# A change to a kernel

A Trainium2 kernel in Tile. Each change is traced through the code before it is run; then its result is given, and at the end why.

## The inputs

From the reference program:

~~~python
kernel_name = 'mk_seq_preln_d4_jaxref_r8_f74b08'
~~~

The reference program's inputs, by name, type and shape:

~~~text
L0_attn_hidden_states: float32 [8, 512, 128]
L0_attn_Wq: float32 [128, 128]
L0_attn_bq: float32 [128]
L0_attn_Wk: float32 [128, 128]
L0_attn_bk: float32 [128]
L0_attn_Wv: float32 [128, 128]
L0_attn_bv: float32 [128]
L0_attn_Wo: float32 [128, 128]
L0_attn_bo: float32 [128]
L0_ffn_w_gate: float32 [352, 128]
L0_ffn_w_up: float32 [352, 128]
L0_ffn_w_down: float32 [128, 352]
L1_attn_Wq: float32 [128, 128]
L1_attn_Aq: float32 [128, 8]
L1_attn_Bq: float32 [8, 128]
L1_attn_Wk: float32 [128, 128]
L1_attn_Ak: float32 [128, 8]
L1_attn_Bk: float32 [8, 128]
L1_attn_Wv: float32 [128, 128]
L1_attn_Av: float32 [128, 8]
L1_attn_Bv: float32 [8, 128]
L1_attn_Wp: float32 [128, 128]
L1_ffn_w1_w: float32 [512, 128]
L1_ffn_w1_s: float32 [512]
L1_ffn_w2_w: float32 [512, 128]
L1_ffn_w2_s: float32 [512]
L1_ffn_h1_w: float32 [512, 512]
L1_ffn_h1_s: float32 [512]
L1_ffn_h2_w: float32 [512, 512]
L1_ffn_h2_s: float32 [512]
L1_ffn_w3_w: float32 [128, 512]
L1_ffn_w3_s: float32 [128]
L2_attn_W_qkv: float32 [384, 128]
L2_ffn_W_r: float32 [128, 128]
L2_ffn_W_k: float32 [128, 128]
L2_ffn_W_v: float32 [128, 128]
L2_ffn_mu_r: float32 [128]
L2_ffn_mu_k: float32 [128]
L3_attn_W_in: float32 [512, 128]
L3_attn_conv_w: float32 [256, 1, 4]
L3_attn_conv_b: float32 [256]
L3_attn_W_x: float32 [32, 256]
L3_attn_B_log: float32 [256, 16]
L3_attn_W_out: float32 [128, 256]
L3_attn_ln_g: float32 [128]
L3_attn_ln_b: float32 [128]
L3_ffn_W_Q: float32 [128, 128]
L3_ffn_W_K: float32 [128, 128]
L3_ffn_W_O: float32 [128, 128]
L3_ffn_W_inv: float32 [128, 128]
L3_ffn_V_fwd: float32 [8, 128, 64]
L3_ffn_W_fwd: float32 [8, 128, 64]
L3_ffn_U_fwd: float32 [8, 128, 64]
L3_ffn_b_fwd: float32 [8, 128]
L3_ffn_V_inv: float32 [8, 128, 64]
L3_ffn_W_inv_exp: float32 [8, 128, 64]
L3_ffn_U_inv: float32 [8, 128, 64]
L3_ffn_b_inv: float32 [8, 128]
L3_ffn_router_w1: float32 [128, 128]
L3_ffn_router_b1: float32 [128]
L3_ffn_router_w2: float32 [8, 128]
L3_ffn_router_b2: float32 [8]
L3_ffn_alpha_bi: float32 []
L3_ffn_expert_bias: float32 [8]
~~~

## The kernel

This version passes the check below. Parts that the changes do not touch are left out, as marked.

~~~python
import math
from contextlib import ExitStack
import concourse.bass as bass
import concourse.tile as tile
from concourse import mybir
from concourse._compat import with_exitstack
from concourse.masks import make_causal_mask, make_identity
F32 = mybir.dt.float32
BF16 = mybir.dt.bfloat16
U32 = mybir.dt.uint32
F32R = mybir.dt.float32r
ENG = mybir.EngineType
ENGINES = {ENG.PE, ENG.Activation, ENG.DVE, ENG.Pool, ENG.SP}
# ... lines 14 to 17 left out
P = 128
B, T, D = 8, 512, 128
NT = T // P
# ... lines 21 to 23 left out
MROW = 31
CROW = 8
R1, R2 = 62, 64
I_FFN = 352
NBLK_I = I_FFN // 16
KCH = ((0, 128), (128, 128), (256, 96))
# ... lines 30 to 37 stand in the diff
    for k in ap.shape[1:]:
        n *= k
    return n
class Engine:
    def __init__(self, plan, key, engine):
        self._plan, self._key, self._engine = plan, key, engine
    def __getattr__(self, op):
        emit = getattr(self._engine, op)
        def call(*args, **kw):
            self._plan.enter(self._key, op, args, kw)
            return emit(*args, **kw)
        return call
class Pieces:
    def __init__(self, plan, tiles):
        self.plan, self.free = plan, list(tiles)
    def ready(self, n):
        if len(self.free) < n:
            return None
        return sorted(self.plan.idle(t) for t in self.free)[n - 1] if n else 0.0
    def take(self):
        t = min(self.free, key=self.plan.idle)
        self.free.remove(t)
        return t
    def give(self, *ts):
        self.free.extend(ts)
class Banks:
    def __init__(self, plan, pairs):
        self.plan, self.pairs = plan, pairs
        self.free = [[True, True] for _ in pairs]
# ... lines 67 to 69 left out
    def options(self):
        out = [(sum(f), self.plan.idle(self._bank(i, h)), i, h) for i, f in enumerate(self.free) for h in range(2) if f[h]]
        return sorted(out)
    def ready(self, n):
        o = self.options()
        return sorted(x[1] for x in o)[n - 1] if len(o) >= n else None
    def pair_ready(self, n):
        o = sorted(self.plan.idle(self.pairs[i]) for i, f in enumerate(self.free) if all(f))
# ... lines 78 to 88 stand in the diff
        return bank
    def take_pair(self):
        i = min((i for i, f in enumerate(self.free) if all(f)), key=lambda i: self.plan.idle(self.pairs[i]))
        self.free[i] = [False, False]
        self.where[id(self.pairs[i])] = (i, None, self.pairs[i])
        return self.pairs[i]
    def give(self, *ts):
        for t in ts:
            i, h, _ = self.where.pop(id(t))
            if h is None:
                self.free[i] = [True, True]
            else:
                self.free[i][h] = True
class Plan:
    TABLES = {AF.Exp: "exp", AF.Tanh: "exp", AF.Gelu: "gelu"}
# ... lines 104 to 113 stand in the diff
            first = (ap.offset % 1024) // 512
            return [(name, h) for h in range(first, 2 if _free(ap) > 512 else first + 1)]
        return [name]
    def idle(self, ap):
# ... lines 118 to 183 stand in the diff
                self.tiles[k] = (w, max(r, end))
# ... lines 185 to 226 stand in the diff
            if what == "pair":
                r = self.pools["bank"].pair_ready(n)
            elif what == "spare":
                r = 0.0 if len(self.pools["slot"].free) >= (n() if callable(n) else n) else None
            else:
                r = self.pools[what].ready(n)
# ... lines 233 to 239 stand in the diff
            first = None
            for s in self.streams:
                t = self.begins(s)
                if t is None:
                    continue
                if s[4] is None:
                    best = s
                    break
                key = s[4][0]
                lag = t - self.t[key]
                first = t if first is None else min(first, t)
            if best is None:
                ready = [(self.begins(s), s[1], i, s) for i, s in enumerate(self.streams)]
                ready = [r for r in ready if r[0] is not None]
                assert ready, [(s[0], s[4] and (s[4][0], s[4][2]), s[3] - self.done) for s in self.streams]
                first = min(r[0] for r in ready)
                best = min((r for r in ready if r[0] <= first + 0.15), key=lambda r: (r[1], r[0], r[2]))[3]
            self.cur = best[0]
            try:
                best[4] = next(best[2])
# ... lines 260 to 267 stand in the diff
    pe, act, dve = Engine(plan, PE, tc.nc.tensor), Engine(plan, ACT, tc.nc.scalar), Engine(plan, DVE, tc.nc.vector)
    pool, sp = Engine(plan, POOL, tc.nc.gpsimd), Engine(plan, SP, tc.nc.sync)
    fixed = ctx.enter_context(tc.tile_pool(name="fixed", bufs=1))
# ... lines 271 to 274 left out
    def const(shape, name, dtype=F32):
        return fixed.tile(shape, dtype, name=name, tag=name)
    slots = plan.pools["slot"] = Pieces(plan, [const([P, T], f"s{i}") for i in range(N_SLOTS)])
    banks = plan.pools["bank"] = Banks(
        plan, [psum.tile([P, 2, 512], F32, tag=f"pair{i}", name=f"pair{i}_") for i in range(4)]
    )
    idle_a = const([P, P], "idle_a", BF16)
    idle_b = const([P, T], "idle_b", BF16)
    opened = []
    def fill(n):
# ... lines 285 to 287 left out
        if o:
            _, _, i, h = max(o, key=lambda x: x[1])
# ... lines 290 to 299 left out
    plan.filler = fill
# ... lines 301 to 308 left out
    x_in = d["x"].rearrange("(b t p) d -> b p t d", b=B, p=P)
    x_out = out.rearrange("(b t p) d -> b p t d", b=B, p=P)
    xs = [const([P, NT, D], f"x{b}") for b in range(B)]
# ... lines 312 to 315 left out
    def load(engine, dst, pack, *fields):
        off = layout[pack][fields[0]][0]
        end = sum(layout[pack][fields[-1]])
        rows = d[pack].shape[0]
        engine.dma_start(out=dst[0:rows, 0 : end - off], in_=d[pack][:, off:end])
# ... lines 321 to 330 left out
    sp.dma_start(out=xs[0], in_=x_in[0])
# ... lines 332 to 334 left out
    rows_t = const([P, n_rows], "rows")
# ... lines 336 to 339 left out
    def moments(src, name, eps=1e-5):
# ... lines 341 to 350 left out
    def normalized(src, nm, engine, spare=0):
        yield need(DVE, src, slot=1, spare=spare)
# ... lines 353 to 360 left out
    def transposed(src, spare=0):
        yield need(PE, src, bank=1, slot=1, spare=spare)
        ps, dst = banks.take(), slots.take()
# ... lines 364 to 368 left out
    def normal_transposed(src, nm, engine, spare=0):
        xn = yield from normalized(src, nm, engine, spare)
# ... lines 371 to 373 left out
    def evacuate(dst, ps, scale=None):
        if plan.t[ACT] <= plan.t[DVE]:
            act.activation(dst, ps, AF.Copy if scale is None else AF.Identity, **({} if scale is None else {"scale": scale}))
        elif scale is None:
# ... lines 378 to 382 left out
    def add_to_x(b, ps):
        dve.tensor_tensor(xs[b], tokens(ps), xs[b], ALU.add)
    qs = [const([P, 4, T], f"q{i}", F32R) for i in range(3)]
    ks = [const([P, 4, T], f"k{i}", F32R) for i in range(3)]
    vas = [const([P, NT, 8, 3, 16], f"va{i}") for i in range(2)]
    spread = {(n, i): dram.tile([P, 4, T], F32R, tag=f"m{n}{i}", name=f"m{n}{i}") for n in "qk" for i in range(2)}
    layers = {}
# ... lines 390 to 396 stand in the diff
            at = 64 * j + row
            engine.dma_start(out=raw(dst[at : at + n]), in_=raw(src.unsqueeze(1).to_broadcast([n, 4, T])))
    def strip(va, tj, h):
        return va[:, tj, h // 2, h % 2 : h % 2 + 2, :].rearrange("p c v -> p (c v)")
# ... lines 401 to 409 stand in the diff
        for which, scale in (("q", 1.0 / math.sqrt(DH)), ("k", 1.0)):
            yield need(PE, xT, bank=1, slot=3)
            ps, f, hi, lo = banks.take(), slots.take(), slots.take(), slots.take()
            pe.matmul(ps, lhsT=L[f"w{which}"], rhs=xT, start=True, stop=True)
            if L[f"b{which}"] is None:
                act.mul(f, ps, scale)
            else:
                act.activation(f, ps, AF.Identity, bias=L[f"b{which}"], scale=scale)
# ... lines 418 to 421 left out
            yield need(SP, hi, lo)
            m = spread[which, place[e] % 2]
            for i, c in enumerate((hi, lo)):
                dst = m[:, i::2, :] if which == "q" else m[:, 2 * i : 2 * i + 2, :]
# ... lines 426 to 431 stand in the diff
            m, dst = spread[which, i // 2 % 2], bufs[i % 3]
            yield need(SP, m, when=lambda: e in prepared and (i < 3 or i - 3 in left))
            kind = (e // B, hb if e // B == 1 else 0)
            if which == "q" and rows_in[i % 3] != kind:
                rows_in[i % 3] = kind
                layers[e // B]["rows"](i % 3, hb)
            v = raw(m.rearrange("(x j y e) c t -> j (e c) x y t", x=2, j=2, y=4))
            for j in range(2):
                sp.dma_start(out=raw(dst[64 * j : 64 * j + 32]), in_=v[j][:, hb])
        arrived.add(i)
    def project_values(e):
        L, xT, va = layers[e // B], xTs.pop(e), vas[place[e] % 2]
        yield need(PE, xT, bank=1)
        psv = banks.take()
        for t in range(NT):
            pe.matmul(psv[:, t * D : (t + 1) * D], lhsT=xT[:, t * P : (t + 1) * P], rhs=L["wv"], start=True, stop=True)
        act.copy(va[:, :, :, 0:3:2, 0:DH], psv.rearrange("p (t x s e) -> p t x s e", t=NT, s=2, e=DH))
        banks.give(psv)
        slots.give(xT)
        if e >= B:
            return
        yield need(PE, va, bank=1, slot=1)
        psu, vs = banks.take(), slots.take()
        for tj in range(NT):
            for x in range(4):
                c = tj * P + 32 * x
                pe.matmul(
                    psu[32 * x : 32 * x + 32, 0:P], lhsT=w("l0a", "later")[:, c : c + 32],
                    rhs=va[:, tj, x // 2 : 8 : 2, x % 2 : x % 2 + 2, :].rearrange("p g c v -> p g (c v)"),
                    start=tj == 0, stop=tj == NT - 1, skip_group_check=True,
                )
        dve.tensor_tensor(
            vs.rearrange("p (g x c) -> p g x c", g=NG, x=4),
            psu[:, 0:P].rearrange("p (g c) -> p g c", g=NG).unsqueeze(2).to_broadcast([P, NG, 4, 32]),
            w("l0a", "own").rearrange("p (g x) -> p g x", g=NG).unsqueeze(3).to_broadcast([P, NG, 4, 32]), ALU.mult,
        )
        banks.give(psu)
        sums_of[e] = vs
    def shift(i):
        e, hb = ORDER[i // 2], i % 2
        kind = e // B
        causal, tri = kind < 2, kind == 1
        L, nm = layers[kind], f"a{i}"
        q, k = qs[i % 3], ks[i % 3]
        mx = small.tile([P, NT, 2, 4], F32, tag="mx", name=f"mx_{nm}", bufs=3)
        for ti in range(NT):
# ... lines 478 to 484 stand in the diff
                    for j in range(2):
                        rows = slice(64 * j, 64 * j + R1)
                        pe.matmul(
                            sc[:, j, gi, :], lhsT=q[rows, p0 + gi, ti * P : (ti + 1) * P],
                            rhs=k[rows, p0 + gi, 0:n], start=gi == 0, stop=not tri and gi == ng - 1,
                            skip_group_check=tri or ng > 1,
# ... lines 491 to 501 stand in the diff
                banks.give(pair)
        m2 = mx.rearrange("p t j x -> p t (j x)")
        if kind == 0:
# ... lines 505 to 507 left out
        yield need(PE, m2, bank=1, slot=2)
        ps, m0, m1 = banks.take(), slots.take(), slots.take()
# ... lines 510 to 515 left out
        yield need(SP, m1)
        for j in range(2):
            for c in range(2):
                at = 64 * j + R1 + c
                sp.dma_start(out=raw(q[at : at + 1]), in_=(m0, m1)[c][4 * j : 4 * j + 4])
        slots.give(m0, m1)
    contexts = {}
    def values(i):
        e, hb = ORDER[i // 2], i % 2
        kind, b = divmod(e, B)
        block, causal, tri = kind == 0, kind < 2, kind == 1
        L, va = layers[kind], vas[i // 2 % 2]
        q, k = qs[i % 3], ks[i % 3]
        if hb == 0:
            yield need(ACT, slot=1)
            contexts[e] = slots.take()
        vs = sums_of.get(e)
        def add(u, j, lhsT, rhs, i0, first, last):
            r = 32 * (2 * j + u)
            pe.matmul(av[r : r + 32, i0:T], lhsT=lhsT, rhs=rhs, start=first, stop=last, skip_group_check=True)
        def sums(s, tj, et):
            i0 = P * tj if causal else 0
            for u in range(2):
                for j in range(2):
                    add(
                        u, j, strip(va, tj, 8 * hb + 4 * j + 2 * u + s), et[2 * u + j][:, i0:T], i0,
                        s == 0 and tj == 0, not block and s == 1 and tj == NT - 1,
                    )
            slots.give(*et)
            if s == 0 and tj == 0:
                opened.append(av)
        av, last = None, None
        for s in range(2):
            for tj in range(NT):
# ... lines 550 to 556 stand in the diff
                        rows = slice(64 * j, 64 * j + R2)
                        pe.matmul(
                            ps[:, i0:T], lhsT=k[rows, p, tj * P : (tj + 1) * P], rhs=q[rows, p, i0:T],
                            start=True, stop=not tri, skip_group_check=tri,
# ... lines 561 to 570 stand in the diff
                        t = slots.take()
                        act.activation(t[:, i0:T], ps[:, i0:T], AF.Exp)
                        et.append(t)
                    banks.give(*pair)
                if av is None:
# ... lines 576 to 588 stand in the diff
                    pe.matmul(ps, lhsT=L["vkeys"][rows, n, :], rhs=q[rows, n, :], start=n == 0, stop=n == 3)
                act.activation(ev, ps, AF.Exp)
# ... lines 591 to 601 stand in the diff
                    for j in range(2):
                        h = 8 * hb + 4 * j + 2 * u + s
                        strip4 = v4[:, h // 2, 2 * (h % 2) : 2 * (h % 2) + 2, :].rearrange("p c v -> p (c v)")
                        add(u, j, strip4, evs[j], 0, False, s == 1)
            slots.give(*evs)
            if hb:
# ... lines 608 to 614 stand in the diff
        act.copy(cT, av)
        banks.give(av)
        yield need(PE, cT, bank=1)
        ps = banks.take()
# ... lines 619 to 623 left out
        rc = small.tile([P, NT, 8, 1], F32, tag="rc", name=f"rc_a{e}_{hb}", bufs=3)
        dve.reciprocal(rc, pv[:, :, :, DH : DH + 1])
        dve.tensor_tensor(
            cx.rearrange("p (t h e) -> p t h e", t=NT, h=NH)[:, :, 8 * hb : 8 * hb + 8, :], pv[:, :, :, 0:DH],
            rc.to_broadcast([P, NT, 8, DH]), ALU.mult,
        )
        banks.give(ps)
    def whole(e, cx):
        kind, b = divmod(e, B)
        wo = layers[kind]["wo"]
        if wo is None:
            yield need(POOL, cx)
            pool.tensor_tensor(xs[b], tokens(cx), xs[b], ALU.add)
            slots.give(cx)
            return
        cT = yield from transposed(cx)
        slots.give(cx)
        yield need(PE, cT, bank=1)
        ps = banks.take()
        for t in range(NT):
            pe.matmul(ps[:, t * D : (t + 1) * D], lhsT=cT[:, t * P : (t + 1) * P], rhs=wo, start=True, stop=True)
        slots.give(cT)
        yield need(DVE, ps)
        add_to_x(b, ps)
        banks.give(ps)
# ... lines 649 to 656 stand in the diff
            dve.tensor_copy(st[0:16].bitcast(F32R), st[0:16])
            act.dma_start(out=raw(r16[i]), in_=st[0:16])
            slots.give(st)
        stage = slots.take()
        dve.memset(stage[0:2], 1.0)
# ... lines 662 to 673 stand in the diff
    def block_rows(i, h):
        const_rows(sp, qs[i], 32, r16[0])
        const_rows(sp, ks[i], 32, r16[1])
    def causal_rows(i, h):
        const_rows(sp, qs[i], 32, r16[2])
        const_rows(sp, ks[i], 32, r16[3])
        for c in range(2):
            for j in range(2):
                sp.dma_start(
                    out=raw(ks[i][64 * j + 32 + c : 64 * j + 33 + c]),
                    in_=raw(al[c, 8 * j + 4 * h : 8 * j + 4 * h + 4, :]),
                )
    def full_rows(i, h):
        const_rows(sp, qs[i], 32, r16[4])
    def block_tables():
# ... lines 689 to 691 left out
        for n in ("bq", "bk"):
            bc = const([P, 1], f"{n}c")
# ... lines 694 to 696 left out
            biases.append(bc)
        bq = const([P, 1], "bqs")
        dve.tensor_scalar(bq, biases[0], 1.0 / math.sqrt(DH), None, ALU.mult)
        x_bias = const([P, D], "x_bias")
        vkeys = parts(shared, 4)
        layers[0] = dict(
            wq=w("l0a", "WqT"), wk=w("l0a", "WkT"), wv=w("l0a", "WvT"), wo=w("l0a", "WoT"), bq=bq, bk=biases[1],
            x_bias=x_bias, vkeys=vkeys, rows=block_rows, engine=pool,
# ... lines 705 to 712 stand in the diff
        yield need(DVE, bvc, slot=1)
        bvb = slots.take()[:, 0:P]
        dve.tensor_copy(bvb, bvc.to_broadcast([P, P]))
        yield need(PE, bvb, w("l0a", "WoT"), rows_t, bank=1)
        psb = banks.take()
        pe.matmul(psb[:, 0:D], lhsT=bvb, rhs=w("l0a", "WoT"), start=True, stop=True)
        dve.tensor_tensor(layers[0]["x_bias"], psb[:, 0:D], row("bo"), ALU.add)
        banks.give(psb)
    def block_keys():
        yield need(SP, slot=2)
        freed[0] = [wa]
        own, later = const([P, NH + 1], "own"), slots.take()
        freed[0].append(later)
# ... lines 726 to 746 stand in the diff
        load(sp, lw, "l1a", "WqT", "WkT", "WvT", "WpT")
        load(sp, lo, "lora", "Bq", "Aq", "Bk")
        load(sp, lo2, "lora", "Ak", "Bv", "Av")
        merged = {}
        for i, n in enumerate("qkv"):
            yield need(PE, lw, lo, lo2, bank=1)
            ps = banks.take()
            pe.matmul(ps[:, 0:D], lhsT=w("lora", f"B{n}"), rhs=w("lora", f"A{n}"), start=True, stop=True)
# ... lines 755 to 759 left out
        yield need(POOL, slot=2)
        st, st2 = slots.take(), slots.take()
        off = layout["l1a"]
        slope = const([NH, 1], "slope")
        for j in range(2):
            for p in range(8):
                h4, hm = 2 * (p // 4) + j, p % 4
                col = off["slope"][0] + h4
                sp.dma_start(
                    out=slope[8 * j + p : 8 * j + p + 1], in_=d["l1a"][32 * hm + CROW : 32 * hm + CROW + 1, col : col + 1]
# ... lines 770 to 772 left out
        sp.dma_start(out=ramp, in_=d["l1a"][CROW, col : col + T].partition_broadcast(NH))
# ... lines 774 to 778 left out
        sp.dma_start(out=raw(al[0]), in_=high)
        sp.dma_start(out=raw(al[1]), in_=ramp)
        n64 = T // 64
        for i, cuts in enumerate((((128, -64, 1, 0.0), (-65, 64, -1, 0.0)), ((-65, 64, -1, -BIG),))):
            yield need(POOL, st2)
# ... lines 784 to 793 left out
            sp.dma_start(out=raw(r16[2 + i]), in_=late)
        slots.give(st, st2)
        tri = const([P, 3, P], "tri", BF16)
        make_identity(tc.nc, tri[:, 0, :])
        make_causal_mask(tc.nc, tri[:, 1, :], -BIG)
        pool.memset(tri[:, 2, :], 0.0)
        pool.affine_select(
            out=tri[:, 2, :], in_=tri[:, 2, :], compare_op=ALU.is_ge, fill=-BIG, base=0, pattern=[[1, P]],
# ... lines 802 to 814 stand in the diff
        lw, wm = slots.take(), slots.take()
        load(sp, lw, "l2a", "WqkvT")
        pool.memset(wm[0:16], 0.0)
        sp.dma_start(out=raw(r16[4]), in_=wm[0:16])
        yield need(POOL, lw)
        qkv = w("l2a", "WqkvT").rearrange("p (h s e) -> p h s e", h=NH, s=3)
        ws = []
        for i in range(3):
            t = wm[:, i * D : (i + 1) * D]
            pool.tensor_copy(t.rearrange("p (h e) -> p h e", h=NH), qkv[:, :, i, :])
            ws.append(t)
        slots.give(lw)
        layers[2] = dict(
            wq=ws[0], wk=ws[1], wv=ws[2], wo=None, bq=None, bk=None, x_bias=None, rows=full_rows, engine=pool,
# ... lines 829 to 831 left out
    def fp4_begin(src, amax, spare):
        nb = amax.shape[-1]
        n = 16 * nb
        yield need(ACT, src, slot=2, spare=spare)
# ... lines 836 to 842 left out
    def fp4_scales(amax, nm):
# ... lines 844 to 847 left out
        sc, rem, step = per_block("sc"), per_block("rem"), per_block("step")
# ... lines 849 to 867 left out
        yield need(DVE, mag, slot=2, spare=spare)
# ... lines 869 to 884 left out
    def fp4(src, nb, nm, spare=4):
        amax = amax_tile(nm, nb)
        mag, sign = yield from fp4_begin(src, amax, spare)
        sc, rs = yield from fp4_scales(amax, nm)
# ... lines 889 to 891 left out
        yield need(SP, slot=3)
# ... lines 893 to 907 left out
        yield need(SP, slot=1, spare=8)
        nat = slots.take()
        sp.dma_start(out=nat[:, 0:I_FFN], in_=d["l0f"][:, off + 6 * D : off + 6 * D + I_FFN])
        wq = yield from fp4(nat, NBLK_I, "wd")
        yield need(PE, wq, bank=1)
        ps = banks.take()
# ... lines 914 to 919 left out
    def fp4_ffn(b):
# ... lines 921 to 926 left out
        amax, found, done, scales = amax_tile(f"h{nm}", 4 * NBLK_I), {}, {}, []
        def at(ap, c):
# ... lines 929 to 969 left out
        def last():
# ... lines 971 to 993 left out
    tern = {}
    def ternary_weights():
# ... lines 996 to 1005 left out
        sc = const([P, 16], "tscales")
# ... lines 1007 to 1055 left out
        ps = banks.take()
# ... lines 1057 to 1095 left out
        yield need(PE, bl, t, bank=1)
        ps = banks.take()
# ... lines 1098 to 1101 left out
        yield need(PE, bl, bank=1, slot=1)
        ps, mix = banks.take(), slots.take()
# ... lines 1104 to 1112 left out
        yield need(POOL, slot=2, spare=8)
# ... lines 1114 to 1131 left out
        yield need(PE, sm, bank=1, slot=1)
        ps, nat = banks.take(), slots.take()
# ... lines 1134 to 1139 left out
        yield need(SP, slot=1)
# ... lines 1141 to 1172 left out
        yield need(SP, slot=3, spare=7)
# ... lines 1174 to 1181 left out
        sp.dma_start(out=st[0:16, 0:P], in_=d["r16"][:, bo : bo + P])
# ... lines 1183 to 1186 left out
        yield need(PE, st, bank=1)
        ps = banks.take()
# ... lines 1189 to 1191 left out
        yield need(PE, st, bank=1)
        ps = banks.take()
# ... lines 1194 to 1223 left out
        yield need(PE, mixed[0], bank=1, slot=1)
# ... lines 1225 to 1232 left out
        yield need(PE, mixed[1], bank=1, slot=1)
# ... lines 1234 to 1240 left out
        yield need(PE, kr, bank=1)
# ... lines 1242 to 1323 left out
    def experts(b):
        nm = f"m{b}"
        xT = yield from normal_transposed(xs[b], nm, pool, first_of("out", b, 2, 9))
        yield need(DVE, xT, slot=1)
# ... lines 1328 to 1370 left out
        yield need(POOL, ex, slot=1)
# ... lines 1372 to 1376 left out
        yield need(PE, e4, bank=1, rw=1)
        ps, rw = banks.take(), rws.take()
# ... lines 1379 to 1385 left out
        yield need(PE, rw, bank=1)
# ... lines 1387 to 1390 left out
        def up(br, c, pr, last):
            for t in range(NT):
                pe.matmul(
                    acc[:, t * D : (t + 1) * D], lhsT=pr[:, t * P : (t + 1) * P],
                    rhs=late["us"][br][:, c * D : (c + 1) * D], start=False, stop=last, skip_group_check=True,
                )
            slots.give(pr)
        for t in range(NT):
            pe.matmul(
                acc[:, t * D : (t + 1) * D], lhsT=rw[:, t * P : (t + 1) * P], rhs=bb,
                start=t == 0, stop=False, skip_group_check=True,
            )
        opened.append(acc)
        for br in range(2):
            for c in range(4):
                cs = slice(c * P, (c + 1) * P)
# ... lines 1407 to 1412 left out
                ps = banks.take()
                pe.matmul(ps, lhsT=late["vw"]["q", br][:, cs], rhs=xT, start=True, stop=True)
# ... lines 1415 to 1421 stand in the diff
                banks.give(ps)
                if waiting is not None:
# ... lines 1424 to 1427 left out
        rws.give(rw)
        yield need(PE, waiting[2])
        opened[:] = [t for t in opened if t is not acc]
# ... lines 1431 to 1433 left out
        banks.give(acc)
        yield need(SP, xs[b])
# ... lines 1436 to 1443 stand in the diff
    plan.add("fullw", 9, full_tables(), after=["att10"])
    plan.add("latew", 9, late_weights(), after=["fullw", "tern4"])
    plan.add("expertw", 9, expert_weights(), after=["latew", "tern7"])
# ... lines 1447 to 1457 stand in the diff
            after.append(f"prep{ORDER[n - 1]}")
# ... lines 1459 to 1464 stand in the diff
        for i in (2 * n, 2 * n + 1):
            plan.add(f"arr{i}", 0, arrive(i), [f"arr{i - 1}"] if i else ["tables"])
            plan.add(f"shift{i}", 4, shift(i), [f"prep{e}", "keys"] + ([f"shift{i - 1}"] if i else []))
            plan.add(f"values{i}", 3, values(i), [f"shift{i}", f"pv{n}"] + ([f"values{i - 1}"] if i else []))
    for b in range(B):
        plan.add(f"quant{b}", 20 + b, fp4_ffn(b), [f"att{b}", "fp4w"] + ([f"quant{b - 1}"] if b else []))
        plan.add(f"tern{b}", 30 + b, ternary_ffn(b), [f"att{B + b}", "ternw"] + ([f"tern{b - 2}"] if b > 1 else []))
        plan.add(f"mix{b}", 40 + 3 * b, channel_mix(b), [f"att{2 * B + b}", "latew"])
# ... lines 1473 to 1475 left out
def _laid_out(i):
    import numpy as np
    f = np.float32
    def chunks(a):
        return a.reshape(-1, P, a.shape[1]).transpose(1, 0, 2).reshape(P, -1)
    def cols(v):
# ... lines 1482 to 1568 left out
    rows = {
# ... lines 1570 to 1598 left out
~~~

## The check

Each version is built for the chip and then run in the instruction-level simulator with its race detector on. The run must end, and the outputs must be finite and agree with the reference within bounds. A version can fail by a data race, a semaphore race, a deadlock, NaN or inf, wrong values, a read of memory that it has not written, or a refusal by the build. The simulator fills memory that was never written with NaN and refuses most reads of bytes that still belong to an earlier tile. Tile gives a tile its slot at its first write; tiles of one tag take their slots in the order in which the code first writes them, while other ready work may be reordered; a deadlock over slots is found when the kernel is built.

## Change 1, to the kernel above

~~~diff
--- before.py
+++ after.py
@@ -30,8 +30,9 @@
 N_SLOTS = 54
 ROUND_HALVES = 1.5 * 2.0**22
 ORDER = tuple(range(3 * B))
-CYCLE = 1 / 2400
-SPELL, ENOUGH, FILLS = 3.4, 0.6, (512, 256, 128)
+CYCLE, LOAD, DRAIN = 1 / 2400, 0.1, 0.1
+WINDOW, BUSY, ENOUGH = 3.413, 0.375, 0.5
+FILLS, SPARE = (512, 256, 128), 0.5
 PE, ACT, DVE, POOL, SP = "PE", "ACT", "DVE", "POOL", "SP"
 def _free(ap):
     n = 1
@@ -78,11 +79,8 @@
         return o[n - 1] if len(o) >= n else None
     def take(self):
         o = self.options()
-        t0 = min(x[1] for x in o)
-        now = max(self.plan.t[PE], t0) + 0.2
-        for _, t, i, h in o:
-            if t <= now:
-                break
+        early = [x for x in o if x[1] <= self.plan.t[PE] - 0.3]
+        _, _, i, h = early[0] if early else min(o, key=lambda x: x[1])
         self.free[i][h] = False
         bank = self._bank(i, h)
         self.where[id(bank)] = (i, h, bank)
@@ -104,10 +102,11 @@
     def __init__(self):
         self.t = {k: 0.0 for k in (PE, ACT, DVE, POOL, SP)}
         self.dma, self.table = 0.0, None
-        self.tiles = {}
+        self.tiles, self.others = {}, {}
         self.pools = {}
         self.streams, self.done = [], set()
-        self.work, self.load, self.filler = [], 0.0, None
+        self.began, self.tiling, self.group = 0.0, (P, P), [None, 0.0, 0]
+        self.loads, self.work, self.warm, self.filler = {}, [], [], None
     def keys(self, ap):
         name = ap.name
         if name.startswith("pair"):
@@ -118,66 +117,65 @@
         return max(max(self.tiles.get(k, (0.0, 0.0))) for k in self.keys(ap))
     def written(self, ap):
         return max(self.tiles.get(k, (0.0, 0.0))[0] for k in self.keys(ap))
-    def cost(self, key, op, out, ins, kw, args):
+    def cost(self, key, op, out, ins):
         n = _free(out)
-        if key == PE:
-            if op == "transpose":
-                return 0.17
-            dt = kw["lhsT"].dtype
-            if dt == F32R:
-                return 0.043 + 0.25e-3 * n
-            if dt == BF16:
-                return 0.03 + 0.25e-3 * n
-            if out.shape[0] <= 32:
-                return 0.035 + 0.415e-3 * n
-            return 0.02 + 1.67e-3 * n
+        bank = any(a.name.startswith("pair") for a in ins)
         if key == ACT:
-            return 0.19 + 0.82e-3 * n
+            return (0.052 if ins[0].name.startswith("pair") else 0.092) + 0.834e-3 * n, 0.125
         if key == DVE:
             if op == "tensor_reduce":
-                return 0.12 + 1.08e-3 * _free(ins[0])
+                return 0.065 + 1.04e-3 * _free(ins[0]), 0.082
             if op == "bn_stats":
-                return 0.27
+                return 0.2, 0.07
             if op == "bn_aggr":
-                return 0.18
+                return 0.1, 0.09
             if op == "reciprocal":
-                return 0.33
+                return 0.24 + 4e-3 * min(n, 32), 0.03
             if op in ("tensor_scalar", "tensor_copy", "memset"):
-                return 0.2 + (1.03e-3 if ins and ins[0].name.startswith("pair") else 0.62e-3) * n
+                return (0.13 + 1.045e-3 * n if bank else max(0.14, 0.06 + 0.6e-3 * n)), 0.085
             if op == "tensor_tensor_scan":
-                return 0.2 + 2.1e-3 * n
-            return 0.2 + 0.98e-3 * n
+                return 0.07 + 2.1e-3 * n, 0.08
+            return 0.09 + 1.05e-3 * n, 0.085
         if op in ("tensor_copy", "memset"):
-            return 0.1 + 1.0e-3 * n
+            return 0.1 + 1.0e-3 * n, 0.08
         if op == "tensor_scalar":
-            return 0.25 + (4.3e-3 if n == 128 else 1.2e-3) * n
-        return (0.3 if n > 4 else 0.9) + 1.9e-3 * n
+            return (0.78 if n == 128 else 0.31 + 2.3e-3 * n), 0.05
+        if op == "tensor_tensor":
+            return (1.14 if n <= 4 else 0.3 + 1.75e-3 * n), 0.05
+        return 1.0, 0.1
     def enter(self, key, op, args, kw):
         aps = [a for a in args if hasattr(a, "offset")] + [v for k, v in kw.items() if k not in ("out",) and hasattr(v, "offset")]
         out = kw["out"] if "out" in kw else aps.pop(0)
-        start = self.t[key]
+        start = 0.0
         for a in aps:
             start = max(start, self.written(a))
-        if not (key == PE and op == "matmul" and kw.get("start") is not True):
+        dma = op == "dma_start"
+        if key == PE or dma:
+            start = max([start] + [self.others.get((k, dma), 0.0) for k in self.keys(out)])
+        else:
             start = max(start, self.idle(out))
-        if op == "dma_start":
-            self.t[key] = start + 0.45
-            n = 4.0 * _free(out) * out.shape[0]
-            self.dma = max(self.dma, start + 0.5) + n / 245e3
+        if key == PE:
+            end = self.array(op, start, _free(out), kw.get("lhsT"))
+        elif op == "dma_start":
+            start = max(start, self.t[key])
+            self.t[key] = start + 0.5
+            self.dma = max(self.dma, start + 0.5) + 4.0 * _free(out) * out.shape[0] / 245e3
             end = self.dma + 1.6
         else:
-            d = self.cost(key, op, out, aps, kw, args)
-            if key == PE:
-                start = self.keep_busy(start)
-                self.worked(start + d, self.array_time(op, out, kw))
+            start = max(start, self.t[key])
             if key == ACT:
                 func = [v for v in list(args) + list(kw.values()) if isinstance(v, AF) and v in self.TABLES]
                 if func and self.TABLES[func[0]] != self.table:
                     self.table = self.TABLES[func[0]]
-                    d += 1.28
-            end = start + d
-            self.t[key] = end
-            end += 0.12
+                    start += 1.28
+            issue, rest = self.cost(key, op, out, aps)
+            self.t[key] = start + issue
+            end = start + issue + rest + 0.05
+        for a in aps + [out]:
+            for k in self.keys(a):
+                for d in (False, True):
+                    if not (dma if d else key == PE):
+                        self.others[k, d] = max(self.others.get((k, d), 0.0), end)
         for a in aps:
             for k in self.keys(a):
                 w, r = self.tiles.get(k, (0.0, 0.0))
@@ -185,42 +183,70 @@
         for k in self.keys(out):
             w, r = self.tiles.get(k, (0.0, 0.0))
             self.tiles[k] = (max(w, end), r)
-    def array_time(self, op, out, kw):
-        n = _free(out)
-        if op == "transpose":
-            return 2 * n * CYCLE
-        lhsT = kw["lhsT"]
-        passes = 4 if lhsT.dtype == F32 else 1
-        return passes * n * CYCLE * lhsT.shape[0] / P * min(_free(lhsT), P) / P
-    def worked(self, end, a):
-        self.work.append((end, a))
-        self.load += a
-        while self.work[0][0] < end - SPELL:
-            self.load -= self.work.pop(0)[1]
-    def keep_busy(self, start):
-        while self.filler is not None and start - self.t[PE] > FILLS[-1] * CYCLE + 0.03:
-            n = next(n for n in FILLS if n * CYCLE + 0.03 < start - self.t[PE])
-            at = self.t[PE] + n * CYCLE + 0.03
-            while self.work and self.work[0][0] < at - SPELL:
-                self.load -= self.work.pop(0)[1]
-            if self.load >= ENOUGH * SPELL:
-                self.t[PE] = min(start, max(self.t[PE] + 0.05, self.work[0][0] + SPELL - (at - self.t[PE]) + 0.001))
+    def array(self, op, ready, n, lhsT):
+        rows, cols = (P, P) if lhsT is None else (lhsT.shape[0], _free(lhsT))
+        full = lhsT is not None and lhsT.dtype == F32
+        tiling = (P if rows > 64 else 64, P if cols > 64 else 64 if cols > 32 else 32)
+        key = (n, full, tiling)
+        if key == self.group[0] and self.group[2] < P * P // (tiling[0] * tiling[1]):
+            begin = max(self.group[1], ready + LOAD)
+            self.group[2] += 1
+        else:
+            begin = self.earliest(ready, tiling)
+            begin = max(self.t[PE], self.fill_wait(begin, ready, tiling))
+            self.group = [key if tiling != (P, P) else None, begin, 1]
+        slow = self.slow(begin)
+        if lhsT is None:
+            time, work = 0.109, 0.109
+        else:
+            time = n * CYCLE * (4 if full else 1)
+            work = time * min(rows, P) / P * min(cols, P) / P
+            if full:
+                time = max(time, 0.223 if tiling[1] == P else 0.11)
+        self.began, self.tiling = begin, tiling
+        self.t[PE] = max(self.t[PE], begin + time * slow)
+        self.worked(begin, work)
+        return begin + time * slow + 0.165 + 0.05
+    def earliest(self, ready, tiling):
+        slow = self.slow(self.t[PE])
+        free = self.began if tiling == self.tiling else self.t[PE] + DRAIN * slow
+        return max(self.t[PE], max(ready, free) + LOAD * slow)
+    def slow(self, t):
+        k = int(t / WINDOW)
+        while len(self.warm) <= k:
+            self.warm.append(self.loads.get(len(self.warm) - 1, 0.0) >= BUSY * WINDOW)
+        return 1 if self.warm[k] else 2
+    def worked(self, t, work):
+        k = int(t / WINDOW)
+        self.loads[k] = self.loads.get(k, 0.0) + work
+        self.work.append((t, work))
+    def fill_wait(self, begin, ready, tiling):
+        while self.filler is not None and begin - self.t[PE] > SPARE:
+            t = self.t[PE] if self.tiling == (P, P) else self.t[PE] + (DRAIN + LOAD)
+            slow = self.slow(t)
+            while self.work and self.work[0][0] < t - WINDOW:
+                self.work.pop(0)
+            if sum(w for _, w in self.work) >= ENOUGH * WINDOW:
+                self.t[PE] = min(begin, t + 0.1)
                 continue
-            if not self.filler(n):
+            n = next((n for n in FILLS if t + n * CYCLE * slow + SPARE / 2 < begin), None)
+            if n is None or not self.filler(n):
                 break
-            self.t[PE] = at
-            self.worked(at, n * CYCLE)
-        return max(start, self.t[PE])
+            self.began, self.tiling, self.group = t, (P, P), [None, 0.0, 0]
+            self.t[PE] = t + n * CYCLE * slow
+            self.worked(t, n * CYCLE)
+            begin = max(begin, self.earliest(ready, tiling))
+        return begin
     def add(self, name, rank, gen, after=()):
         self.streams.append([name, rank, gen, set(after), None])
     def begins(self, s):
         need = s[4]
         if need is None:
             return 0.0 if s[3] <= self.done else None
-        key, tiles, counts, when = need
+        key, tiles, counts, when, tiling = need
         if when is not None and not when():
             return None
-        t = self.t[key]
+        t = 0.0
         for a in tiles:
             t = max(t, self.written(a))
         for what, n in counts.items():
@@ -233,7 +259,7 @@
             if r is None:
                 return None
             t = max(t, r)
-        return t
+        return self.earliest(t, tiling) if key == PE else max(t, self.t[key])
     def run(self):
         while self.streams:
             best = None
@@ -260,8 +286,8 @@
             except StopIteration:
                 self.streams.remove(best)
                 self.done.add(best[0])
-def need(key, *tiles, when=None, **counts):
-    return key, tiles, counts, when
+def need(key, *tiles, when=None, tiling=(P, P), **counts):
+    return key, tiles, counts, when, tiling
 @with_exitstack
 def tile_transformer(ctx: ExitStack, tc: tile.TileContext, d: dict, out: bass.AP, layout: dict):
     plan = Plan()
@@ -390,7 +416,7 @@
     place = {e: n for n, e in enumerate(ORDER)}
     rows_in = [None] * 3
     xTs, sums_of = {}, {}
-    prepared, arrived, left = set(), set(), set()
+    loaded, prepared, arrived, left = {0}, set(), set(), set()
     def const_rows(engine, dst, row, src):
         n = src.shape[0]
         for j in range(2):
@@ -401,9 +427,8 @@
     def prep(e):
         kind, b = divmod(e, B)
         L, nm = layers[kind], f"a{e}"
+        yield need(DVE, when=lambda: b in loaded)
         xn = yield from normalized(xs[b], nm, L["engine"] if b else dve)
-        if L["x_bias"] is not None:
-            pool.tensor_tensor(xs[b], xs[b], L["x_bias"].unsqueeze(1).to_broadcast([P, NT, D]), ALU.add)
         xT = yield from transposed(xn)
         slots.give(xn)
         xTs[e] = xT
@@ -426,6 +451,10 @@
                 sp.dma_start(out=raw(dst), in_=c.unsqueeze(1).to_broadcast([P, 2, T]))
             slots.give(hi, lo)
         prepared.add(e)
+    def biased(e):
+        b = e % B
+        yield need(POOL, layers[0]["x_bias"], xs[b])
+        pool.tensor_tensor(xs[b], xs[b], layers[0]["x_bias"].unsqueeze(1).to_broadcast([P, NT, D]), ALU.add)
     def arrive(i):
         e, hb = ORDER[i // 2], i % 2
         for which, bufs in (("q", qs), ("k", ks)):
@@ -478,7 +507,7 @@
             n = P * (ti + 1) if causal else T
             ng = T // n if n <= 256 else 1
             for p0 in range(0, 4, ng):
-                yield need(PE, q, k, pair=1, when=lambda: i in arrived)
+                yield need(PE, q, k, pair=1, when=lambda: i in arrived, tiling=(64, P))
                 pair = banks.take_pair()
                 sc = pair[:, :, 0 : ng * n].rearrange("p j (g n) -> p j g n", g=ng)
                 for gi in range(ng):
@@ -491,11 +520,10 @@
                         )
                 for c in range(2 if tri else 0):
                     for j in range(2):
-                        rows, at = slice(64 * j, 64 * j + 64), slice(64 * c, 64 * c + 64)
-                        o = n - P + 64 * c
+                        rows, o = slice(64 * j, 64 * j + 64), n - P + 64 * c
                         pe.matmul(
-                            sc[at, j, :, o : o + 64], lhsT=L["masks"][rows, 0, :],
-                            rhs=L["masks"][rows, 1, :].unsqueeze(1).to_broadcast([64, ng, 64]),
+                            sc[:, j, :, o : o + 64], lhsT=L["eyes"][rows, c, :],
+                            rhs=L["masks"][rows, 0, :].unsqueeze(1).to_broadcast([64, ng, 64]),
                             start=False, stop=c == 1, skip_group_check=True,
                         )
                 dve.tensor_reduce(mx[:, ti, :, p0 : p0 + ng], sc, AX.X, ALU.max)
@@ -550,7 +578,7 @@
                 i0 = P * tj if causal else 0
                 et = []
                 for u in range(2):
-                    yield need(PE, q, k, bank=2, slot=2)
+                    yield need(PE, q, k, bank=2, slot=2, tiling=(64, P))
                     p = 2 * u + s
                     pair = [banks.take() for j in range(2)]
                     for j, ps in enumerate(pair):
@@ -561,10 +589,9 @@
                         )
                     for c in range(2 if tri else 0):
                         for j, ps in enumerate(pair):
-                            rows, at = slice(64 * j, 64 * j + 64), slice(64 * c, 64 * c + 64)
-                            o = i0 + 64 * c
+                            rows, o = slice(64 * j, 64 * j + 64), i0 + 64 * c
                             pe.matmul(
-                                ps[at, o : o + 64], lhsT=L["masks"][rows, 0, :], rhs=L["masks"][rows, 2, :],
+                                ps[:, o : o + 64], lhsT=L["eyes"][rows, c, :], rhs=L["masks"][rows, 1, :],
                                 start=False, stop=c == 1, skip_group_check=True,
                             )
                     for j, ps in enumerate(pair):
@@ -576,13 +603,13 @@
                     yield need(PE, bank=1)
                     av = banks.take()
                 if last is not None:
-                    yield need(PE, last[2][3], va)
+                    yield need(PE, last[2][3], va, tiling=(P, 32))
                     sums(*last)
                 last = (s, tj, et)
         evs = []
         if block:
             for j in range(2):
-                yield need(PE, q, bank=1, slot=1)
+                yield need(PE, q, bank=1, slot=1, tiling=(64, P))
                 ps, ev = banks.take(), slots.take()
                 rows = slice(64 * j, 64 * j + R2)
                 for n in range(4):
@@ -591,11 +618,11 @@
                 banks.give(ps)
                 evs.append(ev)
         left.add(i)
-        yield need(PE, last[2][3], va)
+        yield need(PE, last[2][3], va, tiling=(P, 32))
         opened[:] = [t for t in opened if t is not av]
         sums(*last)
         if block:
-            yield need(PE, vs, *evs)
+            yield need(PE, vs, *evs, tiling=(P, 32))
             v4 = vs.rearrange("p (x c v) -> p x c v", x=8, c=4)
             for s in range(2):
                 for u in range(2):
@@ -608,7 +635,10 @@
                 slots.give(sums_of.pop(e))
         plan.add(f"half{i}", 1, half(e, hb, av, contexts[e]))
         if hb:
-            plan.add(f"att{e}", 1, whole(e, contexts.pop(e)), after=[f"half{i - 1}", f"half{i}"])
+            plan.add(
+                f"att{e}", 1, whole(e, contexts.pop(e)),
+                after=[f"half{i - 1}", f"half{i}"] + ([f"bias{e}"] if block else []),
+            )
     def half(e, hb, av, cx):
         yield need(ACT, av, slot=1)
         cT = slots.take()
@@ -649,8 +679,10 @@
     r16 = dram.tile([5, 16, T], F32R, tag="r16", name="r16")
     ones_r = dram.tile([2, T], F32R, tag="ones_r", name="ones_r")
     al = dram.tile([2, NH, T], F32R, tag="al", name="al")
-    masks = const([P, 3, 64], "masks", BF16)
+    masks = const([P, 2, 64], "masks", BF16)
+    eyes = const([P, 2, P], "eyes", BF16)
     def first_tables():
+        yield need(ACT)
         for i, n in enumerate(("qconst", "kconst")):
             st = slots.take()
             act.dma_start(out=st[0:16], in_=source("l0a", n)[CROW : CROW + 16])
@@ -662,12 +694,14 @@
         sp.dma_start(out=raw(ones_r), in_=stage[0:2])
         slots.give(stage)
         for i in range(3):
+            yield need(DVE)
             dve.memset(raw(ks[i]), 0.0)
+            yield need(POOL)
             pool.memset(raw(qs[i]), 0.0)
+            yield need(SP, ks[i])
             const_rows(sp, ks[i], R1, ones_r)
-            if i == 0:
-                yield need(DVE)
         for va in vas:
+            yield need(POOL)
             pool.memset(va, 0.0)
             for c in (0, 2):
                 pool.memset(va[:, :, :, c, DH : DH + 1], 1.0)
@@ -705,8 +739,7 @@
         )
     def block_tables_late():
         yield need(SP)
-        sp.dma_start(out=xs[1], in_=x_in[1])
-        pool.dma_start(out=rows_t, in_=d["rows"].partition_broadcast(P))
+        sp.dma_start(out=rows_t, in_=d["rows"].partition_broadcast(P))
         bvc = const([P, 1], "bvc")
         at = layout["rows"]["bv"][0]
         act.dma_start(out=bvc, in_=d["rows"][at : at + D].unsqueeze(1))
@@ -726,21 +759,24 @@
         load(sp, later, "l0a", "later")
         load(sp, own[:, 0:NH], "l0a", "own")
         load(sp, own[:, NH : NH + 1], "l0a", "floor")
-        for b in range(2, B):
-            sp.dma_start(out=xs[b], in_=x_in[b])
-        yield need(POOL, slot=1)
+        yield need(POOL, slot=1, when=lambda: "tables" in plan.done)
         vst = slots.take()
         pool.memset(vst, 0.0)
         v4 = parts(vst, 4)
         src = source("l0a", "vkeys").rearrange("(s r) c -> r s c", r=32)
         for j in range(2):
-            pool.dma_start(out=v4[64 * j + 32 : 64 * j + 48], in_=src[CROW : CROW + 16])
+            act.dma_start(out=v4[64 * j + 32 : 64 * j + 48], in_=src[CROW : CROW + 16])
             for c in range(2):
                 r = 64 * j + 62 + c
-                pool.dma_start(out=v4[r : r + 1], in_=src[MROW : MROW + 1])
+                act.dma_start(out=v4[r : r + 1], in_=src[MROW : MROW + 1])
         yield need(DVE, vst)
         dve.tensor_copy(layers[0]["vkeys"], v4)
         slots.give(vst)
+    def load_x():
+        for b in range(1, B):
+            yield need(SP, when=lambda: 2 * b - 4 in arrived or b == 1)
+            sp.dma_start(out=xs[b], in_=x_in[b])
+            loaded.add(b)
     def causal_tables():
         yield need(SP, slot=4)
         lw, lo, lo2, wm = slots.take(), slots.take(), slots.take(), slots.take()
@@ -802,13 +838,15 @@
             channel_multiplier=-1,
         )
         yield need(DVE, tri)
-        for i in range(3):
-            for j in range(2):
-                at = slice(64 * j, 64 * j + 64)
-                dve.tensor_copy(masks[at, i, :], tri[at, i, at])
+        dve.memset(eyes, 0.0)
+        for j in range(2):
+            at = slice(64 * j, 64 * j + 64)
+            for i in range(2):
+                dve.tensor_copy(masks[at, i, :], tri[at, 1 + i, at])
+                dve.tensor_copy(eyes[at, i, 64 * i : 64 * i + 64], tri[at, 0, at])
         layers[1] = dict(
             wq=merged["q"], wk=merged["k"], wv=merged["v"], wo=wm[:, 3 * D : 4 * D], bq=None, bk=None, x_bias=None,
-            masks=masks, rows=causal_rows, engine=dve,
+            masks=masks, eyes=eyes, rows=causal_rows, engine=dve,
         )
     def full_tables():
         yield need(SP, slot=2)
@@ -1415,7 +1453,7 @@
                 yield need(DVE, ps, pr)
                 dve.tensor_tensor(pr, ps, pr, ALU.mult)
                 banks.give(ps)
-                yield need(PE, rw, bank=1)
+                yield need(PE, rw, bank=1, tiling=(64, P))
                 ps = banks.take()
                 pe.matmul(ps, lhsT=sels[br][:, cs], rhs=rw, start=True, stop=True)
                 dve.tensor_tensor(pr, ps, pr, ALU.mult)
@@ -1436,8 +1474,9 @@
         sp.dma_start(out=x_out[b], in_=xs[b])
     block_tables()
     plan.add("tables", 0, first_tables())
-    plan.add("bias", 0, block_tables_late())
-    plan.add("keys", 1, block_keys(), after=["bias"])
+    plan.add("bias", 0, block_tables_late(), after=["prep0"])
+    plan.add("x", 1, load_x(), after=["prep0"])
+    plan.add("keys", 1, block_keys(), after=["prep0"])
     plan.add("causal", 8, causal_tables(), after=["half3"])
     plan.add("fp4w", 9, fp4_weights(), after=["shift0"])
     plan.add("ternw", 9, ternary_weights(), after=["att5", "causal"])
@@ -1447,11 +1486,11 @@
     plan.add("blockend", 0, block_end(), after=["att7"])
     plan.add("fp4end", 0, fp4_free(), after=[f"fp4{b}" for b in range(B)])
     plan.add("ternend", 0, ternary_end(), after=[f"tern{b}" for b in range(B)])
-    before = {0: "bias", 1: "fp4", 2: "tern"}
-    tables = {0: "bias", 1: "causal", 2: "fullw"}
+    before = {1: "fp4", 2: "tern"}
+    tables = {0: None, 1: "causal", 2: "fullw"}
     for n, e in enumerate(ORDER):
         kind, b = divmod(e, B)
-        after = [tables[kind]]
+        after = [tables[kind]] if kind else []
         if kind:
             after.append(f"{before[kind]}{b}")
         if n:
@@ -1459,6 +1498,8 @@
         if n > 1:
             after.append(f"arr{2 * n - 3}")
         plan.add(f"prep{e}", 1, prep(e), after)
+        if kind == 0:
+            plan.add(f"bias{e}", 5, biased(e), [f"prep{e}", "bias"])
         plan.add(
             f"pv{n}", 2, project_values(e), [f"prep{e}", "keys"] + ([f"half{2 * n - 3}", f"pv{n - 1}"] if n > 1 else [])
         )
~~~

### Trace

1. Hunks in order.
- Constants: `SPELL` goes; `LOAD, DRAIN, WINDOW, BUSY, SPARE` come.
- `Banks.take`: another choice among free bank halves.
- `Plan.__init__`, `cost`, `enter`, `array`, `earliest`, `slow`, `worked`, `fill_wait`, `begins`, `need`: the build-time clock, the fillers and a `tiling` field.
- `loaded`, `prep`, `biased`: `x_bias` is added to `xs[b]` in its own stream on Pool.
- `shift`, `values`: mask matmuls write 128 partitions from `eyes` and `masks[rows, 0/1]`; `tiling` hints.
- `att{e}` waits on `bias{e}` for block layers.
- `masks` is [P,2,64], new `eyes` [P,2,P], both bf16.
- `first_tables`: more yields. `block_tables_late`: `rows_t` by SP. `block_keys`: DMAs on ACT, a `when`. `load_x` is new.
- `causal_tables` fills `masks` and `eyes`. One hint in `experts`. Stream dependencies change.

2. Mask arithmetic. Is `eyes` the right stationary operand? For j=1, i=0: `eyes[64:128, 0, 0:64] = tri[64:128, 0, 64:128]`, the identity's lower diagonal block, so eyes[64+r,0,r]=1. With `lhsT=L["eyes"][rows, c, :]`, output partition 64c+r receives mask row r, and the other 64 partitions receive 0. For c=1 the ones lie at columns 64..127. The rest comes from `dve.memset(eyes, 0.0)`, which precedes the copies. The old form wrote partitions 64c..64c+63 with the same block, so the sum is the same plus zeros.

3. Mask indices. Old `masks[:,1]` held `tri[...,1,...]` and `masks[:,2]` held `tri[...,2,...]`. New `tri[at, 1 + i, at]` puts them at 0 and 1; `shift` reads 0 and `values` reads 1. No reader of index 2 is printed. `L["eyes"]` is used only where `tri`, kind 1, and `layers[1]` carries `eyes=eyes`.

4. Shapes. ti=0: n=128, ng=4, o = 0 and 64; output [128,4,64], rhs [64,4,64], 256 columns within one bank. ti=1: n=256, ng=2, o=128 and 192. ti=3: n=512, ng=1, o=384 and 448, end 512. In `values` tj=3: i0=384, columns 384 to 512. All fit 2 KiB. Both operands are bf16, starting at partition 0 or 64.

5. Do row tiles now share a bank? `sc[:, j, ...]` is bank j of the pair and is fed by rows 64j; in `values` each `ps` is a separate `banks.take()`. Row tile j stays in its own bank. The Trainium skill's PSUM page says different row tiles in one bank collide; that case does not arise here.

6. Accumulation bits. The QK matmul with `start=gi == 0` clears the bank, later gi overwrite their columns, and between them they set the bits on ng*n=512 columns (384 at n=384) over all quadrants. In `values`, `ps[:, i0:T]` with start covers the mask columns. `start=False` thus adds everywhere, including the zero half, onto written data. No NaN can enter, since `eyes` is fully initialised.

7. Bank choice. `early` takes halves idle by `t[PE]-0.3`, otherwise the one with the smallest `idle` time. Both come from `options`, which lists only free halves, so no live bank is handed out. The choice changes speed, while Tile orders the reuse.

8. Planner code as Python. Does every `cost` branch return a pair? ACT, each DVE branch, Pool copy, scalar, tensor and the final `1.0, 0.1` do. `begins` unpacks five fields and `need` returns five; `s[4][0]` and `s[4][2]` remain valid. `slow(0)` appends from `loads.get(-1, 0.0)`, giving False. Does `fill_wait` end? Its `continue` branch moves `t[PE]` forward at least 0.1 or to `begin`; the fill branch advances it; otherwise it breaks. The body of `fill` is partly left out; its signature and use are unchanged. It picks free banks, else presumably something from `opened`, whose handling did not move.

9. `prep0` before `bias`. `after` is empty for n=0, and 0 is in `loaded`. `layers[0]` is set by `block_tables()`, called before any stream. Weights and `biases` come from that call or earlier, so their writers stay ahead. Lines 353-360 of `normalized` are left out; the printed signature passes no table row.

10. `rows_t` for other readers. `bias` has rank 0, and its first step needs only SP, so it begins at `t[SP]`. Any other SP step begins no earlier. Hence it is issued before `arr0`, and so before `shift0` and `fp4w`. SP cannot cast; `bvc`, an F32 tile, is already loaded from `d["rows"]` through ACT, which cannot cast either, so the dtype agrees. The vkeys DMAs on ACT read the same kind of source as `st` in `first_tables`.

11. `biased`. It follows `prep{e}` in emission, so `normalized` reads the unbiased `xs[b]` as before, and Tile tracks the write after the read. `need(POOL, layers[0]["x_bias"], ...)` sits behind stream `bias`, which writes `x_bias`. Readers of the residual wait on `att{e}`, which now waits on `bias{e}`. The value is kept: the same sum, at most in another place.

12. Late `xs`. `load_x`: b=1 at once, b=2 after arr0, b=3 after arr2, b=7 after arr10. Is there a cycle? arr10 belongs to e=5, needing prep5 and x5, which needs arr6, of e=3. Each points backward. `prep{e}` waits `b in loaded`; `loaded.add(b)` follows the DMA's emission, and Tile orders the data. The lambda reads b while its generator is suspended on that b.

13. Yields in `first_tables`. Could `project_values` write `va` before `pool.memset(va, 0.0)` is emitted? `pv0` needs `keys`, and `block_keys` holds at `when=lambda: "tables" in plan.done`. That line closes it. `arr0` waits for `tables`, so the `ks`/`qs` memsets and `const_rows` come first. `tables` itself waits for nothing in `keys`, so no loop.

14. Space. `eyes` adds 512 bytes per partition, `masks` loses 128: net 384. The largest printed groups (54 slots 110592, xs 16384, q/k 49152, va 12288) are well below the limit; part of the remainder is left out and no total can be formed.

15. Slot order. The new clock reorders streams, and rotating tags such as `mx` and `rc` (bufs=3) depend on it. `shift{i}` is chained, `mx` is used inside one stream, and `rc` is written and read in one uninterrupted stretch. Outside `first_tables`, whose `need(ACT)` counts no slot, the streams take slots and banks after `need` with counts, and `spare` guards remain. Some tags in left-out lines cannot be checked.

16. Weighing. No printed line fails. The riskiest new access is the full-width mask matmul, closed by `dve.memset(eyes, 0.0)` and the covering QK start; next is `va`, closed by the `when` in `block_keys`. The residual risk is a stall from reordering in unseen parts. A pass is forecast.

Verdict before the run: it passes the check (chance of passing: 83 in 100).

### Result

The version passed the check. It also gave the right result on a Trainium2 chip.

## Why change 1 passed

A near version read memory that it had not written, or went out of bounds:

~~~text
RuntimeError: Attempt to read data for sbuf tensor x1_136 (id: 68) accessed memory that's uninitialized
~~~

From that version to this one:

~~~diff
--- before.py
+++ after.py
@@ -417,5 +417,5 @@
     rows_in = [None] * 3
     xTs, sums_of = {}, {}
-    prepared, arrived, left = set(), set(), set()
+    loaded, prepared, arrived, left = {0}, set(), set(), set()
     def const_rows(engine, dst, row, src):
         n = src.shape[0]
@@ -428,4 +428,5 @@
         kind, b = divmod(e, B)
         L, nm = layers[kind], f"a{e}"
+        yield need(DVE, when=lambda: b in loaded)
         xn = yield from normalized(xs[b], nm, L["engine"] if b else dve)
         xT = yield from transposed(xn)
@@ -739,5 +740,4 @@
     def block_tables_late():
         yield need(SP)
-        sp.dma_start(out=xs[1], in_=x_in[1])
         sp.dma_start(out=rows_t, in_=d["rows"].partition_broadcast(P))
         bvc = const([P, 1], "bvc")
@@ -774,7 +774,8 @@
         slots.give(vst)
     def load_x():
-        for b in range(2, B):
-            yield need(SP, when=lambda: 2 * b - 3 in arrived)
+        for b in range(1, B):
+            yield need(SP, when=lambda: 2 * b - 4 in arrived or b == 1)
             sp.dma_start(out=xs[b], in_=x_in[b])
+            loaded.add(b)
     def causal_tables():
         yield need(SP, slot=4)
@@ -1475,5 +1476,5 @@
     plan.add("tables", 0, first_tables())
     plan.add("bias", 0, block_tables_late(), after=["prep0"])
-    plan.add("x", 1, load_x())
+    plan.add("x", 1, load_x(), after=["prep0"])
     plan.add("keys", 1, block_keys(), after=["prep0"])
     plan.add("causal", 8, causal_tables(), after=["half3"])
~~~

The weakest place is the first read of `xs[1]`. Stream `prep1` has `after = []` plus `prep0`, so no stream dependency puts the load ahead of it. The planner does not supply that order either: `written` gives 0.0 for a tile with no recorded write, so an unloaded `xs[1]` looks ready.

What holds is `yield need(DVE, when=lambda: b in loaded)` together with `loaded.add(b)`, which runs only after `sp.dma_start(out=xs[b], in_=x_in[b])` has been emitted. This comes from the code. Tile then orders the read behind the DMA.

The near version lacked the gate. It loaded `xs[1]` in `block_tables_late`, which becomes eligible after `prep0`, as `prep1` does. `begins` for the load is bound by `t[SP]`, for `prep1` by `t[DVE]`, so the read could be emitted first. The message names `x1_136`, and `xs` is built with `f"x{b}"`. It does not name the reading instruction; likely it is the first one in `normalized`.

In the kernel before the change, `tables = {0: "bias", ...}` put `prep1` behind the stream holding that DMA. For b from 2 up, the near version's `2 * b - 3 in arrived` set no order against `prep{b}` either; a failure there is not run.

The trace in hindsight. Step 12 decided it: "`prep{e}` waits `b in loaded`; `loaded.add(b)` follows the DMA's emission". Its numbers recount: arr0 for b=2, arr2 for b=3, arr10 for b=7. Step 14 also recounts: 512 less 128 is 384, and the four groups of buffers that it lists sum to 188416 bytes per partition.

Step 16 ranked the mask matmul and `va` as riskiest, while the near version's fault lay in the `xs` loads. Step 8 guessed ("presumably") about the left-out body of `fill`. Step 9 rested on left-out lines of `normalized` and the weight loads, step 15 on unseen tags, and step 14 formed no total. The result settles these doubts for this build: it fits, no stall occurs, and the chip's result is right.

To carry over. When a change to a generator-based planner removes a stream dependency or moves a load to another stream, check that each first reader is gated on the load having been emitted, because a tile with no recorded write counts as ready at 0.0 here.
